# A change to a kernel

A Trainium2 kernel in Tile. Each change is traced through the code before it is run; then its result is given, and at the end why.

## The inputs

From the reference program:

~~~python
kernel_name = 'mk_adj_resnorm_d4_adj_128_71c0ae'
~~~

The reference program's inputs, by name, type and shape:

~~~text
x: float32 [16, 1024, 128]
adj: int32 [16, 1024, 1024]
L0_gnn_kernel_1: float32 [128, 256]
L0_gnn_bias_1: float32 [256]
L0_gnn_gamma_1: float32 [256]
L0_gnn_beta_1: float32 [256]
L0_gnn_kernel_2: float32 [256, 128]
L0_gnn_bias_2: float32 [128]
L0_gnn_gamma_2: float32 [128]
L0_gnn_beta_2: float32 [128]
L1_gnn_W: float32 [128, 128]
L1_gnn_b_W: float32 [128]
L1_gnn_a1: float32 [128]
L1_gnn_a2: float32 [128]
L1_gnn_b_a: float32 []
L2_gnn_a_0: float32 [128]
L2_gnn_a_1: float32 [128]
L2_gnn_a_2: float32 [128]
L2_gnn_a_3: float32 [128]
L3_gnn_a_0: float32 [128, 1]
L3_gnn_a_1: float32 [128, 1]
L3_gnn_a_2: float32 [128, 1]
L3_gnn_a_3: float32 [128, 1]
~~~

## The kernel

This version passes the check below. Parts that the changes do not touch are left out, as marked.

~~~python
from contextlib import ExitStack
import concourse.bass as bass
import concourse.tile as tile
from concourse import mybir
from concourse.masks import make_identity
from concourse._compat import with_exitstack
F32 = mybir.dt.float32
I32 = mybir.dt.int32
U8 = mybir.dt.uint8
AF = mybir.ActivationFunctionType
ALU = mybir.AluOpType
AX = mybir.AxisListType
PSUM = bass.MemoryType.PSUM
P = 128
BN_EPS = 0.001
LN_EPS = 1e-5
SLOPE = 0.2
NEG0 = -1e30
NEG = -9e15 / SLOPE
V_BIAS1, V_GAMMA1, V_BETA1, V_BIAS2, V_GAMMA2, V_BETA2, V_BW, V_A1, V_A2, V_L2, V_L3 = (
    0, 2, 4, 6, 7, 8, 9, 10, 11, 12, 16)
N_VECS = 20
BF16 = mybir.dt.bfloat16
F8 = mybir.dt.float8e4
U32 = mybir.dt.uint32
TINY = 2.0 ** -9
SHIFT = 40.0
LOW, HIGH = 1e-26, 1e36
# ... lines 29 to 42 left out
):
    nc = tc.nc
    B, N, D = x.shape
    assert D == P and N % 512 == 0
    C = N // P
    H = N // 512
    G = C // 4
    const = ctx.enter_context(tc.tile_pool(name="const", bufs=1))
    state = ctx.enter_context(tc.tile_pool(name="state", bufs=1))
    small = ctx.enter_context(tc.tile_pool(name="small", bufs=4))
    ps_big = ctx.enter_context(tc.tile_pool(name="ps_big", bufs=2, space=PSUM))
    ps_tr = ctx.enter_context(tc.tile_pool(name="ps_tr", bufs=2, space=PSUM))
    ps_acc = ctx.enter_context(tc.tile_pool(name="ps_acc", bufs=2, space=PSUM))
    ident = const.tile([P, P], F32, name="ident")
    make_identity(nc, ident)
    vec = const.tile([P, N_VECS], F32, name="vec")
    nc.sync.dma_start(vec, vecs)
    k1_sb = const.tile([P, 2 * D], F32, name="k1_sb")
    nc.sync.dma_start(k1_sb, k1)
    k2_sb = const.tile([P, 2, D], F32, name="k2_sb")
    nc.sync.dma_start(k2_sb, k2.rearrange("(h p) d -> p h d", p=P))
    w1_sb = const.tile([P, D], F32, name="w1_sb")
    nc.sync.dma_start(w1_sb, w1)
    bw_row = const.tile([P, D], F32, name="bw_row")
    nc.sync.dma_start(bw_row, b_w.to_broadcast([P, D]))
    ba_col = const.tile([P, 1], F32, name="ba_col")
    nc.sync.dma_start(ba_col, b_a.to_broadcast([P, 1]))
    a1_rep = const.tile([P, P], F32, name="a1_rep")
    nc.vector.tensor_copy(a1_rep, vec[:, V_A1:V_A1 + 1].to_broadcast([P, P]))
    neg_half = const.tile([P, C], F32, name="neg_half")
    nc.vector.memset(neg_half, -0.5)
    negm = const.tile([P, B * C], F32, name="negm")
    rsum = const.tile([P, B * C], F32, name="rsum")
    stats1 = const.tile([P, 2, B * H, 6], F32, name="stats1")
    stats2 = const.tile([P, B * H, 6], F32, name="stats2")
    hid = [state.tile([P, N], F32, name=f"hid{b}") for b in range(B)]
    def rsqrt(dst, var, eps, n):
        t = small.tile([P, C], F32, name="rs_t")
        nc.gpsimd.tensor_scalar(t[:, :n], var, eps, 1.0, ALU.add, ALU.mult)
        nc.gpsimd.tensor_tensor(dst, t[:, :n], neg_half[:, :n], ALU.pow)
    def transpose_to(dst, src):
        for g in range(G):
            pt = ps_tr.tile([P, 4, P], F32, name="pt")
            for k in range(4):
                c = 4 * g + k
                nc.tensor.transpose(pt[:, k, :], src[:, c * P:(c + 1) * P], ident)
            nc.scalar.copy(dst[:, 4 * g:4 * g + 4, :], pt)
    def batch_norm_affine(scale, shift, stats, bias, gamma, beta):
        mv = small.tile([P, 2], F32, name="bn_mv")
        nc.vector.bn_aggr(mv, stats)
        rstd = small.tile([P, 1], F32, name="bn_rstd")
        rsqrt(rstd, mv[:, 1:2], BN_EPS, 1)
        nc.vector.tensor_mul(scale, rstd, gamma)
        mean = small.tile([P, 1], F32, name="bn_mean")
        nc.vector.tensor_add(mean, mv[:, 0:1], bias)
        off = small.tile([P, 1], F32, name="bn_off")
        nc.vector.tensor_sub(off, bias, mean)
        nc.vector.scalar_tensor_tensor(shift, off, scale, beta, ALU.mult, ALU.add)
    with tc.tile_pool(name="l0", bufs=3) as l0, tc.tile_pool(name="wn", bufs=2) as wnp:
        def masked_logits(b, c, with_max):
            at = l0.tile([P, N], I32, name="at", bufs=4)
            nc.sync.dma_start(at, adjt[b, c * P:(c + 1) * P, :])
            pen = l0.tile([P, N], F32, name="pen", bufs=2)
            nc.vector.tensor_scalar(pen, at, 0.0, NEG0, ALU.is_equal, ALU.mult)
            lg = l0.tile([P, N], F32, name="lg")
            nc.vector.tensor_tensor(lg, at, pen, ALU.add)
            if with_max is not None:
                nc.vector.tensor_reduce(with_max, lg, AX.X, ALU.max)
            return lg
        for b in range(B):
            xn = l0.tile([P, C, D], F32, name="xn", bufs=2)
            nc.sync.dma_start(xn, x[b].rearrange("(c p) d -> p c d", p=P))
            for h in range(H):
                wn = wnp.tile([P, C, 512], F32, name="wn")
                for q in range(4):
                    c = 4 * h + q
                    col = b * C + c
                    mx = small.tile([P, 1], F32, name="mx")
                    lg = masked_logits(b, c, mx)
                    nc.vector.tensor_scalar(negm[:, col:col + 1], mx, -1.0, None, ALU.mult)
                    sm = small.tile([P, 1], F32, name="sm")
                    nc.scalar.activation(lg, lg, AF.Exp, bias=negm[:, col:col + 1], accum_out=sm)
                    rs = small.tile([P, 1], F32, name="rs")
# ... lines 126 to 130 left out
                pz = ps_acc.tile([P, 512], F32, name="pacc")
# ... lines 132 to 135 left out
                pr = ps_big.tile([P, 2, 512], F32, name="pbig")
# ... lines 137 to 140 left out
        scale1 = const.tile([P, 2], F32, name="scale1")
        shift1 = const.tile([P, 2], F32, name="shift1")
# ... lines 143 to 147 left out
        for b in range(B):
            rbn = l0.tile([P, 2, N], F32, name="rbn", bufs=2)
            for h in range(H):
                cols = slice(h * 512, (h + 1) * 512)
                pr = ps_big.tile([P, 2, 512], F32, name="pbig")
# ... lines 153 to 157 left out
            vn = l0.tile([P, C, D], F32, name="vn", bufs=2)
            for g in range(G):
                pv = ps_tr.tile([P, 4, P], F32, name="pt")
# ... lines 161 to 169 left out
            pp = [ps_acc.tile([P, 512], F32, name="pacc") for _ in range(H)]
# ... lines 171 to 181 left out
    zero = const.tile([P, 1], F32, name="zero")
    nc.vector.memset(zero, 0.0)
    scale2 = const.tile([P, 1], F32, name="scale2")
    shift2 = const.tile([P, 1], F32, name="shift2")
    batch_norm_affine(scale2, shift2, stats2.rearrange("p n k -> p (n k)"), zero,
                      vec[:, V_GAMMA2:V_GAMMA2 + 1], vec[:, V_BETA2:V_BETA2 + 1])
    loads = ctx.enter_context(tc.tile_pool(name="loads", bufs=2))
    masks = ctx.enter_context(tc.tile_pool(name="masks", bufs=C))
    rows = ctx.enter_context(tc.tile_pool(name="rows", bufs=2))
    work = ctx.enter_context(tc.tile_pool(name="work", bufs=1))
    class Norm:
        def __init__(self):
            self.res = rows.tile([P, C, D], F32, name="res", bufs=1)
            self.mv = small.tile([P, C, 2], F32, name="ln_mv", bufs=2)
        def collect(self, c):
            st = small.tile([P, 6], F32, name="ln_st")
            nc.vector.bn_stats(st, self.res[:, c, :])
            nc.vector.bn_aggr(self.mv[:, c, :], st)
        def apply(self):
            rstd = small.tile([P, C], F32, name="ln_rstd", bufs=2)
            rsqrt(rstd, self.mv[:, :, 1], LN_EPS, C)
            y = rows.tile([P, C, D], F32, name="xl")
            for c in range(C):
                nc.vector.tensor_scalar(y[:, c, :], self.res[:, c, :], self.mv[:, c, 0:1],
                                        rstd[:, c:c + 1], ALU.subtract, ALU.mult)
            return y
    def residual_of_transposed(src, xin):
        norm = Norm()
        for g in range(G):
            pt = ps_tr.tile([P, 4, P], F32, name="pt")
            for k in range(4):
                c = 4 * g + k
                nc.tensor.transpose(pt[:, k, :], src[:, c * P:(c + 1) * P], ident)
            nc.vector.tensor_add(norm.res[:, 4 * g:4 * g + 4, :], pt, xin[:, 4 * g:4 * g + 4, :])
            for k in range(4):
                norm.collect(4 * g + k)
        return norm.apply()
    def transposed(xl):
        xt = work.tile([P, N], F32, name="xt")
        transpose_to(xt.rearrange("p (c d) -> p c d", d=P), xl.rearrange("p c d -> p (c d)"))
        return xt
    def attention_layer(b, xin):
        xt = transposed(xin)
        ph = ps_big.tile([P, N], F32, name="pbig")
# ... lines 226 to 228 left out
        ht = work.tile([P, N], F32, name="ht")
        nc.scalar.activation(ht, ph, AF.Identity, bias=vec[:, V_BW:V_BW + 1])
        ps1 = ps_big.tile([P, N], F32, name="pbig")
# ... lines 232 to 234 left out
        s1 = work.tile([P, N], F32, name="s1")
        nc.scalar.copy(s1, ps1)
        ps2 = ps_tr.tile([P, 4, P], F32, name="pt")
# ... lines 238 to 240 left out
        s2 = small.tile([P, C], F32, name="s2", bufs=2)
        nc.vector.tensor_scalar(s2, ps2[:, 0, :C], ba_col, None, ALU.add)
        hn = work.tile([P, C, D], F32, name="hn")
        phn = ps_big.tile([P, C, D], F32, name="pbig")
# ... lines 245 to 247 left out
        po = [ps_acc.tile([P, 512], F32, name="pacc") for _ in range(H)]
        for c in range(C):
            at = loads.tile([P, N], I32, name="adjt", bufs=3)
            nc.sync.dma_start(at, adjt[b, c * P:(c + 1) * P, :])
            pen = work.tile([P, N], F32, name="penalty", bufs=2)
            nc.vector.tensor_scalar(pen, at, 0.0, NEG, ALU.is_le, ALU.mult)
            e = work.tile([P, N], F32, name="e", bufs=3)
            nc.vector.scalar_tensor_tensor(e, s1, s2[:, c:c + 1], pen, ALU.add, ALU.add)
            nc.vector.scalar_tensor_tensor(e, e, SLOPE, e, ALU.mult, ALU.max)
            nm = small.tile([P, 1], F32, name="nm")
            nc.vector.tensor_reduce(nm, e, AX.X, ALU.max, negate=True)
            sm = small.tile([P, 1], F32, name="sm")
            nc.scalar.activation(e, e, AF.Exp, bias=nm, accum_out=sm)
            rs = small.tile([P, 1], F32, name="rs")
            nc.vector.reciprocal(rs, sm)
            hs = work.tile([P, D], F32, name="hs", bufs=2)
# ... lines 264 to 267 left out
        ot = work.tile([P, N], F32, name="ht")
# ... lines 269 to 271 left out
    def relation_masks(b):
        ms = []
        for c in range(C):
            an = loads.tile([P, N], I32, name="adjn")
            nc.sync.dma_start(an, adj[b, c * P:(c + 1) * P, :])
            m = masks.tile([P, 4, N], U8, name="mask")
            for k in range(4):
                nc.vector.tensor_scalar(m[:, k, :], an, float(k + 1), None, ALU.is_equal)
            ms.append(m)
        return ms
    def relation_layer(xin, ms, v0):
        xt = transposed(xin)
        hw = []
        for k in range(4):
            t = work.tile([P, N], F32, name="hw", bufs=4)
# ... lines 287 to 289 left out
        def weights(c):
            e = work.tile([P, N], F32, name="e", bufs=3)
            nc.gpsimd.memset(e, NEG)
            for k in range(4):
                ps = ps_big.tile([P, N], F32, name="pbig")
# ... lines 295 to 300 left out
            nm = small.tile([P, 1], F32, name="nm")
            nc.vector.tensor_reduce(nm, e, AX.X, ALU.max, negate=True)
            sm = small.tile([P, 1], F32, name="sm")
            nc.scalar.activation(e, e, AF.Exp, bias=nm, accum_out=sm)
            rs = small.tile([P, 1], F32, name="rs")
            nc.vector.reciprocal(rs, sm)
            return e, rs
        def combine(c, e, rs):
            et = work.tile([P, C, P], F32, name="et", bufs=2)
            transpose_to(et, e)
            po = ps_acc.tile([P, 512], F32, name="pacc")
            for m in range(C):
                nc.tensor.matmul(po[:, :D], et[:, m, :], xin[:, m, :], start=(m == 0),
                                 stop=(m == C - 1))
            nc.vector.scalar_tensor_tensor(norm.res[:, c, :], po[:, :D], rs, xin[:, c, :],
                                           ALU.mult, ALU.add)
            norm.collect(c)
        last = None
# ... lines 319 to 325 left out
    for b in range(B):
        x0 = loads.tile([P, C, D], F32, name="x0")
        nc.sync.dma_start(x0, x[b].rearrange("(c p) d -> p c d", p=P))
        nc.scalar.activation(hid[b], hid[b], AF.Identity, bias=shift2, scale=scale2)
        xl = residual_of_transposed(hid[b], x0)
        xl = attention_layer(b, xl)
        ms = relation_masks(b)
        xl = relation_layer(xl, ms, V_L2)
        xl = relation_layer(xl, ms, V_L3)
        nc.gpsimd.dma_start(out[b].rearrange("(c p) d -> p c d", p=P), xl)
@with_exitstack
def fast_path(ctx, tc, x, adj, adjt, k1, k2, w1, vecs, b_w, b_a, out, bad):
    nc = tc.nc
    B, N, D = x.shape
    C = N // P
    H = N // 512
    G = C // 4
    const = ctx.enter_context(tc.tile_pool(name="fconst", bufs=1))
    small = ctx.enter_context(tc.tile_pool(name="fsmall", bufs=4))
    dram = ctx.enter_context(tc.tile_pool(name="fdram", bufs=1, space=bass.MemoryType.DRAM))
    ps_big = ctx.enter_context(tc.tile_pool(name="fps_big", bufs=2, space=PSUM))
    ps_tr = ctx.enter_context(tc.tile_pool(name="fps_tr", bufs=2, space=PSUM))
    ps_acc = ctx.enter_context(tc.tile_pool(name="fps_acc", bufs=2, space=PSUM))
    ident = const.tile([P, P], F32, name="f_ident")
    make_identity(nc, ident)
    vec = const.tile([P, N_VECS], F32, name="f_vec")
    nc.sync.dma_start(vec, vecs)
    k1_sb = const.tile([P, 2 * D], F32, name="f_k1")
    nc.sync.dma_start(k1_sb, k1)
    k2_sb = const.tile([P, 2, D], F32, name="f_k2")
    nc.sync.dma_start(k2_sb, k2.rearrange("(h p) d -> p h d", p=P))
    w1a = const.tile([P, D + 1], F32, name="f_w1a")
    nc.sync.dma_start(w1a[:, :D], w1)
    bw_row = const.tile([P, D], F32, name="f_bw_row")
    nc.sync.dma_start(bw_row, b_w.to_broadcast([P, D]))
    ba_col = const.tile([P, 1], F32, name="f_ba_col")
    nc.sync.dma_start(ba_col, b_a.to_broadcast([P, 1]))
    neg_half = const.tile([P, C], F32, name="f_neg_half")
    nc.vector.memset(neg_half, -0.5)
    neg_shift = const.tile([P, 1], F32, name="f_neg_shift")
    nc.vector.memset(neg_shift, -SHIFT)
    sq_bias = const.tile([P, 1], F32, name="f_sq_bias")
    nc.vector.memset(sq_bias, -0.5)
    rsum = const.tile([P, B * C], F32, name="f_rsum")
    stats1 = const.tile([P, 2, B * H, 6], F32, name="f_stats1")
    stats2 = const.tile([P, B * H, 6], F32, name="f_stats2")
    sums = const.tile([P, 3, B * C], F32, name="f_sums")
    squares = const.tile([P, B, C], F32, name="f_squares")
    people = dram.tile([B, P, N], F32, name="f_people")
    def rsqrt(dst, var, eps, n):
        t = small.tile([P, C], F32, name="f_rs_t")
        nc.gpsimd.tensor_scalar(t[:, :n], var, eps, 1.0, ALU.add, ALU.mult)
        nc.gpsimd.tensor_tensor(dst, t[:, :n], neg_half[:, :n], ALU.pow)
    def batch_norm_affine(scale, shift, stats, gamma, beta):
        mv = small.tile([P, 2], F32, name="f_bn_mv")
        nc.vector.bn_aggr(mv, stats)
        rstd = small.tile([P, 1], F32, name="f_bn_rstd")
        rsqrt(rstd, mv[:, 1:2], BN_EPS, 1)
        nc.vector.tensor_mul(scale, rstd, gamma)
        off = small.tile([P, 1], F32, name="f_bn_off")
        nc.vector.tensor_mul(off, mv[:, 0:1], scale)
        nc.vector.tensor_sub(shift, beta, off)
    def split3(dst, src, pool):
        rest = pool.tile([P, C, D], F32, name="f_rest")
        nc.scalar.copy(dst[:, :, 0:D], src)
        nc.vector.tensor_sub(rest, src, dst[:, :, 0:D])
        nc.scalar.copy(dst[:, :, D:2 * D], rest)
        nc.vector.tensor_sub(dst[:, :, 2 * D:3 * D], rest, dst[:, :, D:2 * D])
    def load_adj(dst, src, b):
        for q in range(0, C, 2):
            nc.sync.dma_start(dst[:, q:q + 2, :],
                              src[b, q * P:(q + 2) * P, :].rearrange("(c p) n -> p c n", p=P))
    with tc.tile_pool(name="f_l0", bufs=2) as l0, tc.tile_pool(name="f_zt", bufs=1) as ztp:
        zts = [ztp.tile([P, N], F32, name=f"f_zt{b}") for b in range(B)]
        for b in range(B):
            at = l0.tile([P, C, N], I32, name="f_at")
            load_adj(at, adj, b)
            xn = l0.tile([P, C, D], F32, name="f_xn")
            nc.sync.dma_start(xn, x[b].rearrange("(c p) d -> p c d", p=P))
            xs = l0.tile([P, C, 3 * D + 4], BF16, name="f_xs")
            split3(xs, xn, l0)
            nc.gpsimd.memset(xs[:, :, 3 * D:], 1.0)
            a8 = at.bitcast(F8)
            zr = l0.tile([P, C, D], F32, name="f_zr")
            cnt = small.tile([P, C], F32, name="f_cnt")
            for c in range(C):
                junk = l0.tile([P, N], BF16, name="f_junk", bufs=1)
                nc.scalar.activation(junk, at[:, c, :], AF.Square, bias=sq_bias,
                                     accum_out=squares[:, b, c:c + 1])
                pz = ps_acc.tile([P, 512], F32, name="f_pacc")
                for j in range(C):
                    nc.tensor.matmul(pz[:, :3 * D + 1], a8[:, j, c * 512:(c + 1) * 512:4],
                                     xs[:, j, :3 * D + 1], start=(j == 0), stop=(j == C - 1))
                nc.vector.tensor_reduce(
                    zr[:, c, :], pz[:, :3 * D].rearrange("p (k d) -> p d k", k=3), AX.X, ALU.add)
                nc.scalar.copy(cnt[:, c:c + 1], pz[:, 3 * D:3 * D + 1])
            rs = rsum[:, b * C:(b + 1) * C]
            nc.vector.tensor_scalar(cnt, cnt, TINY, None, ALU.max)
            nc.vector.reciprocal(rs, cnt)
            nc.vector.tensor_mul(zr, zr, rs[:, :, None].to_broadcast([P, C, D]))
            for g in range(G):
                pt = ps_tr.tile([P, 4, P], F32, name="f_pt")
                for k in range(4):
                    nc.tensor.transpose(pt[:, k, :], zr[:, 4 * g + k, :], ident)
                nc.scalar.copy(zts[b][:, g * 512:(g + 1) * 512], pt.rearrange("p k d -> p (k d)"))
            for h in range(H):
                pr = ps_big.tile([P, 2, 512], F32, name="f_pbig")
                for s in range(2):
                    nc.tensor.matmul(pr[:, s, :], k1_sb[:, s * P:(s + 1) * P],
                                     zts[b][:, h * 512:(h + 1) * 512], start=True, stop=True)
                    nc.vector.bn_stats(stats1[:, s, b * H + h, :], pr[:, s, :])
        scale1 = const.tile([P, 2], F32, name="f_scale1")
        shift1 = const.tile([P, 2], F32, name="f_shift1")
        pk = ps_tr.tile([P, 4, P], F32, name="f_pt")
        k1t = const.tile([P, 2, P], F32, name="f_k1t")
        for s in range(2):
            nc.tensor.transpose(pk[:, s, :], k1_sb[:, s * P:(s + 1) * P], ident)
        nc.scalar.copy(k1t, pk[:, 0:2, :])
        k2s = const.tile([P, 2, D], F32, name="f_k2s")
        sh_rep = const.tile([P, 2, P], F32, name="f_sh_rep")
        for s in range(2):
            batch_norm_affine(
                scale1[:, s:s + 1], shift1[:, s:s + 1], stats1[:, s].rearrange("p n k -> p (n k)"),
                vec[:, V_GAMMA1 + s:V_GAMMA1 + s + 1], vec[:, V_BETA1 + s:V_BETA1 + s + 1])
            nc.vector.tensor_scalar(k2s[:, s, :], k2_sb[:, s, :], scale1[:, s:s + 1], None, ALU.mult)
            nc.vector.tensor_copy(sh_rep[:, s, :], shift1[:, s:s + 1].to_broadcast([P, P]))
        pm = ps_acc.tile([P, 512], F32, name="f_pacc")
        m = const.tile([P, D], F32, name="f_m")
        for s in range(2):
            nc.tensor.matmul(pm[:, :D], k1t[:, s, :], k2s[:, s, :], start=(s == 0), stop=(s == 1))
        nc.scalar.copy(m, pm[:, :D])
        pc = ps_acc.tile([P, 512], F32, name="f_pacc")
        row = const.tile([P, D], F32, name="f_row")
        for s in range(2):
            nc.tensor.matmul(pc[:, :D], sh_rep[:, s, :], k2_sb[:, s, :], start=(s == 0), stop=(s == 1))
        nc.scalar.copy(row, pc[:, :D])
        for b in range(B):
            at = l0.tile([P, C, N], I32, name="f_at")
            load_adj(at, adjt, b)
            a8 = at.bitcast(F8)
            vn = l0.tile([P, C, D], F32, name="f_xn")
            for g in range(G):
                pv = ps_tr.tile([P, 4, P], F32, name="f_pt")
                for k in range(4):
                    c = 4 * g + k
                    nc.tensor.matmul(pv[:, k, :], zts[b][:, c * P:(c + 1) * P], m,
                                     start=True, stop=True)
                nc.vector.tensor_tensor(vn[:, 4 * g:4 * g + 4, :], pv,
                                        row[:, None, :].to_broadcast([P, 4, D]), ALU.add)
            nc.vector.tensor_mul(
                vn, vn, rsum[:, b * C:(b + 1) * C][:, :, None].to_broadcast([P, C, D]))
            vs = l0.tile([P, C, 3 * D + 4], BF16, name="f_xs")
            split3(vs, vn, l0)
            pp = ps_big.tile([P, H, 512], F32, name="f_pbig")
            for c in range(C):
                for k in range(3):
                    for h in range(H):
                        nc.tensor.matmul(pp[:, h, :], vs[:, c, k * D:(k + 1) * D],
                                         a8[:, c, h * 2048:(h + 1) * 2048:4],
                                         start=(c == 0 and k == 0), stop=(c == C - 1 and k == 2))
            po = l0.tile([P, N], F32, name="f_zr")
            nc.scalar.copy(po, pp.rearrange("p h n -> p (h n)"))
            for h in range(H):
                nc.vector.bn_stats(stats2[:, b * H + h, :], po[:, h * 512:(h + 1) * 512])
            nc.scalar.dma_start(people[b], po)
    scale2 = const.tile([P, 1], F32, name="f_scale2")
    shift2 = const.tile([P, 1], F32, name="f_shift2")
    batch_norm_affine(scale2, shift2, stats2.rearrange("p n k -> p (n k)"),
                      vec[:, V_GAMMA2:V_GAMMA2 + 1], vec[:, V_BETA2:V_BETA2 + 1])
    pw = ps_tr.tile([P, 4, P], F32, name="f_pt")
    nc.tensor.transpose(pw[:, 0, :], w1a[:, :D], ident)
    w1t = const.tile([P, P], F32, name="f_w1t")
    nc.scalar.copy(w1t, pw[:, 0, :])
    reps = const.tile([P, 2, P], F32, name="f_reps")
    nc.vector.tensor_copy(reps[:, 0, :], vec[:, V_A1:V_A1 + 1].to_broadcast([P, P]))
    nc.vector.tensor_copy(reps[:, 1, :], vec[:, V_BW:V_BW + 1].to_broadcast([P, P]))
    a12 = const.tile([P, 1], F32, name="f_a12")
    nc.vector.tensor_add(a12, vec[:, V_A1:V_A1 + 1], vec[:, V_A2:V_A2 + 1])
    pa = ps_acc.tile([P, 512], F32, name="f_pacc")
    nc.tensor.matmul(pa[:, 0:P], w1t, reps[:, 0, :], start=True, stop=True)
    wa1_rep = const.tile([P, P], F32, name="f_wa1_rep")
    nc.scalar.copy(wa1_rep, pa[:, 0:P])
    pb = ps_acc.tile([P, 512], F32, name="f_pacc")
    nc.tensor.matmul(pb[:, 0:1], w1t, vec[:, V_A2:V_A2 + 1], start=True, stop=True)
    nc.scalar.copy(w1a[:, D:D + 1], pb[:, 0:1])
    pd = ps_acc.tile([P, 512], F32, name="f_pacc")
    nc.tensor.matmul(pd[:, 0:1], reps[:, 1, :], a12, start=True, stop=True)
    k0 = const.tile([P, 1], F32, name="f_k0")
    nc.vector.tensor_tensor(k0, pd[:, 0:1], ba_col, ALU.add)
    nc.vector.tensor_scalar(k0, k0, -0.8, None, ALU.mult)
    loads = ctx.enter_context(tc.tile_pool(name="f_loads", bufs=1))
    rows = ctx.enter_context(tc.tile_pool(name="f_rows", bufs=1))
    work = ctx.enter_context(tc.tile_pool(name="f_work", bufs=2))
    mats = ctx.enter_context(tc.tile_pool(name="f_mats", bufs=2 * C))
    xls = [rows.tile([P, C, D + 1], F32, name=f"f_xl{i}") for i in range(4)]
    for t in xls:
        nc.gpsimd.memset(t[:, :, D:D + 1], 1.0)
    def adj_rows(b, c):
        at = loads.tile([P, N], I32, name="f_adjt", bufs=5)
        nc.sync.dma_start(at, adjt[b, c * P:(c + 1) * P, :])
        return at
    class Layer:
        def __init__(self, y):
            self.y = y
            self.res = work.tile([P, C, D], F32, name="f_res")
            self.mv = small.tile([P, C, 2], F32, name="f_ln_mv")
        def collect(self, c):
            st = small.tile([P, 6], F32, name="f_ln_st")
            nc.vector.bn_stats(st, self.res[:, c, :])
            nc.vector.bn_aggr(self.mv[:, c, :], st)
        def norm(self, g):
            four = slice(4 * g, 4 * g + 4)
            rstd = small.tile([P, 4], F32, name="f_ln_rstd")
            rsqrt(rstd, self.mv[:, four, 1], LN_EPS, 4)
            off = small.tile([P, 4], F32, name="f_ln_off")
            nc.vector.scalar_tensor_tensor(off, self.mv[:, four, 0], -1.0, rstd, ALU.mult, ALU.mult)
            for k in range(4):
                c = 4 * g + k
                nc.scalar.activation(self.y[:, c, :D], self.res[:, c, :], AF.Identity,
                                     bias=off[:, k:k + 1], scale=rstd[:, k:k + 1])
    def transposed(xt, xl, g):
        pt = ps_tr.tile([P, 4, P], F32, name="f_pt")
        for k in range(4):
            nc.tensor.transpose(pt[:, k, :], xl[:, 4 * g + k, :D], ident)
        nc.scalar.copy(xt[:, g * 512:(g + 1) * 512], pt.rearrange("p k d -> p (k d)"))
    def first_norm(b, y):
        x0 = loads.tile([P, C, D], F32, name="f_x0")
        nc.sync.dma_start(x0, x[b].rearrange("(c p) d -> p c d", p=P))
        pt_sb = loads.tile([P, N], F32, name="f_pt_sb")
        nc.sync.dma_start(pt_sb, people[b])
        nc.scalar.activation(pt_sb, pt_sb, AF.Identity, bias=shift2, scale=scale2)
        layer = Layer(y)
        for g in range(G):
            four = slice(4 * g, 4 * g + 4)
            pt = ps_tr.tile([P, 4, P], F32, name="f_pt")
            for k in range(4):
                c = 4 * g + k
                nc.tensor.transpose(pt[:, k, :], pt_sb[:, c * P:(c + 1) * P], ident)
            nc.vector.tensor_add(layer.res[:, four, :], pt, x0[:, four, :])
            for k in range(4):
                layer.collect(4 * g + k)
            layer.norm(g)
            yield
    def attention_layer(b, xl, y):
        xt = work.tile([P, N], F32, name="f_xt")
        ps1 = ps_big.tile([P, N], F32, name="f_pbig")
        for g in range(G):
            transposed(xt, xl, g)
            cols = slice(g * 512, (g + 1) * 512)
            nc.tensor.matmul(ps1[:, cols], wa1_rep, xt[:, cols], start=True, stop=True)
        u = work.tile([P, N], F32, name="f_u", bufs=1)
        nc.scalar.activation(u, ps1, AF.Exp)
        u2 = work.tile([P, N], F32, name="f_u2", bufs=1)
        nc.scalar.activation(u2, ps1, AF.Exp, scale=SLOPE)
        yield
        hn = work.tile([P, C, D], F32, name="f_hn", bufs=1)
        r = small.tile([P, C], F32, name="f_r", bufs=2)
        for c0 in range(0, C, 3):
            n = min(3, C - c0)
            ph = ps_tr.tile([P, 4, P], F32, name="f_pt")
# ... lines 586 to 594 left out
        sm = small.tile([P, C], F32, name="f_sm", bufs=2)
        rs = sums[:, 0, b * C:(b + 1) * C]
        hs = work.tile([P, C, D], F32, name="f_hs", bufs=1)
        for c in range(C):
            t = work.tile([P, N], F32, name="f_t")
            nc.vector.scalar_tensor_tensor(t, u2, r[:, c:c + 1], u, ALU.mult, ALU.max)
            e = mats.tile([P, N], F32, name="f_mat")
# ... lines 602 to 610 left out
        layer = Layer(y)
        for c in range(C):
            po = ps_acc.tile([P, 512], F32, name="f_pacc")
# ... lines 614 to 622 left out
    def relation_layer(b, which, xl, a, y):
        xt = work.tile([P, N], F32, name="f_xt")
        hw = work.tile([P, N], F32, name="f_hw")
# ... lines 626 to 629 left out
        pm = []
        for c in range(C):
            ps = ps_big.tile([P, N], F32, name="f_pbig")
# ... lines 633 to 636 left out
            e1 = work.tile([P, N], F32, name="f_t")
            nc.scalar.activation(e1, ps, AF.Exp, bias=neg_shift)
            e2 = work.tile([P, N], F32, name="f_e2")
            nc.scalar.activation(e2, ps, AF.Exp, bias=neg_shift, scale=SLOPE)
            nc.vector.tensor_max(e1, e1, e2)
            m_c = mats.tile([P, N], F32, name="f_mat")
# ... lines 643 to 645 left out
        layer = Layer(y)
        rs = sums[:, which, b * C:(b + 1) * C]
        for c in range(C):
            po = ps_acc.tile([P, 512], F32, name="f_pacc")
# ... lines 650 to 659 left out
    def batch(b):
        ya, yb = xls[2 * (b % 2):2 * (b % 2) + 2]
        yield from first_norm(b, ya)
        yield from attention_layer(b, ya, yb)
        yield from relation_layer(b, 1, yb, vec[:, V_L2:V_L2 + 1], ya)
        yield from relation_layer(b, 2, ya, vec[:, V_L3:V_L3 + 1], yb)
        nc.gpsimd.dma_start(out[b].rearrange("(c p) d -> p c d", p=P), yb[:, :, :D])
    half = (2 + 2 + 2 * C + 2 * (1 + 2 * C)) // 2
    active, started, steps = [], 0, 0
    while active or started < B:
# ... lines 670 to 672 left out
        for g in list(active):
            if next(g, g) is g:
                active.remove(g)
        steps += 1
    n = 3 * B * C
    flat = sums.rearrange("p l n -> p (l n)")
    good = const.tile([P, 2, n], F32, name="f_good")
    nc.vector.tensor_scalar(good[:, 0, :], flat, 1 / HIGH, None, ALU.is_ge)
    nc.vector.tensor_scalar(good[:, 1, :], flat, 1 / LOW, None, ALU.is_le)
    binary = const.tile([P, B * C], F32, name="f_binary")
    nc.vector.tensor_scalar(binary, squares.rearrange("p b c -> p (b c)"), 0.25 * N, None, ALU.is_equal)
    worst = const.tile([P, 2], F32, name="f_worst")
    nc.vector.tensor_reduce(worst[:, 0:1], good.rearrange("p k n -> p (k n)"), AX.X, ALU.min)
    nc.vector.tensor_reduce(worst[:, 1:2], binary, AX.X, ALU.min)
    both = const.tile([P, 1], F32, name="f_both")
    nc.vector.tensor_mul(both, worst[:, 0:1], worst[:, 1:2])
    nc.vector.tensor_scalar(both, both, -1.0, 1.0, ALU.mult, ALU.add)
    ones = const.tile([P, 1], F32, name="f_ones")
    nc.vector.memset(ones, 1.0)
    pf = ps_acc.tile([P, 512], F32, name="f_pacc")
    nc.tensor.matmul(pf[0:1, 0:1], both, ones, start=True, stop=True)
    nc.vector.tensor_copy(bad, pf[0:1, 0:1])
def kernel_body(tc, x, adj, adjt, k1, k2, w1, vecs, b_w, b_a, out):
    nc = tc.nc
    args = (x, adj, adjt, k1, k2, w1, vecs, b_w, b_a, out)
    with tc.tile_pool(name="flag", bufs=1) as flag:
        bad = flag.tile([1, 1], I32, name="bad")
        fast_path(tc, *args, bad)
        seen = nc.values_load(bad[0:1, 0:1], min_val=0, max_val=P)
        with tc.If(seen > 0):
            general_path(tc, *args)
def kernel(x, adj, L0_gnn_kernel_1, L0_gnn_bias_1, L0_gnn_gamma_1, L0_gnn_beta_1, L0_gnn_kernel_2,
           L0_gnn_bias_2, L0_gnn_gamma_2, L0_gnn_beta_2, L1_gnn_W, L1_gnn_b_W, L1_gnn_a1, L1_gnn_a2,
           L1_gnn_b_a, L2_gnn_a_0, L2_gnn_a_1, L2_gnn_a_2, L2_gnn_a_3, L3_gnn_a_0, L3_gnn_a_1,
           L3_gnn_a_2, L3_gnn_a_3):
    import numpy as np
    import concourse.bacc as bacc
    from concourse.bass_utils import run_bass_kernel_spmd
# ... lines 711 to 714 left out
    adj = np.asarray(adj)
# ... lines 716 to 728 left out
    for name, a in laid.items():
        a = np.ascontiguousarray(a)
        arrays[f"in_{name}_dram"] = a
        args.append(nc.dram_tensor(f"in_{name}_dram", a.shape, mybir.dt.from_np(a.dtype),
                                   kind="ExternalInput").ap())
    args.append(nc.dram_tensor("out_0_dram", laid["x"].shape, F32, kind="ExternalOutput").ap())
# ... lines 735 to 739 left out
~~~

## The check

Each version is built for the chip and then run in the instruction-level simulator with its race detector on. The run must end, and the outputs must be finite and agree with the reference within bounds. A version can fail by a data race, a semaphore race, a deadlock, NaN or inf, wrong values, a read of memory that it has not written, or a refusal by the build. The simulator fills memory that was never written with NaN and refuses most reads of bytes that still belong to an earlier tile. Tile gives a tile its slot at its first write; tiles of one tag take their slots in the order in which the code first writes them, while other ready work may be reordered; a deadlock over slots is found when the kernel is built.

## Change 1, to the kernel above

~~~diff
--- before.py
+++ after.py
@@ -343,9 +343,6 @@
     const = ctx.enter_context(tc.tile_pool(name="fconst", bufs=1))
     small = ctx.enter_context(tc.tile_pool(name="fsmall", bufs=4))
     dram = ctx.enter_context(tc.tile_pool(name="fdram", bufs=1, space=bass.MemoryType.DRAM))
-    ps_big = ctx.enter_context(tc.tile_pool(name="fps_big", bufs=2, space=PSUM))
-    ps_tr = ctx.enter_context(tc.tile_pool(name="fps_tr", bufs=2, space=PSUM))
-    ps_acc = ctx.enter_context(tc.tile_pool(name="fps_acc", bufs=2, space=PSUM))
     ident = const.tile([P, P], F32, name="f_ident")
     make_identity(nc, ident)
     vec = const.tile([P, N_VECS], F32, name="f_vec")
@@ -366,9 +363,6 @@
     nc.vector.memset(neg_shift, -SHIFT)
     sq_bias = const.tile([P, 1], F32, name="f_sq_bias")
     nc.vector.memset(sq_bias, -0.5)
-    rsum = const.tile([P, B * C], F32, name="f_rsum")
-    stats1 = const.tile([P, 2, B * H, 6], F32, name="f_stats1")
-    stats2 = const.tile([P, B * H, 6], F32, name="f_stats2")
     sums = const.tile([P, 3, B * C], F32, name="f_sums")
     squares = const.tile([P, B, C], F32, name="f_squares")
     people = dram.tile([B, P, N], F32, name="f_people")
@@ -376,122 +370,180 @@
         t = small.tile([P, C], F32, name="f_rs_t")
         nc.gpsimd.tensor_scalar(t[:, :n], var, eps, 1.0, ALU.add, ALU.mult)
         nc.gpsimd.tensor_tensor(dst, t[:, :n], neg_half[:, :n], ALU.pow)
-    def batch_norm_affine(scale, shift, stats, gamma, beta):
-        mv = small.tile([P, 2], F32, name="f_bn_mv")
-        nc.vector.bn_aggr(mv, stats)
+    srow = const.tile([P, B * C], F32, name="f_srow")
+    ones = const.tile([P, P], F32, name="f_ones")
+    nc.vector.memset(ones, 1.0)
+    grams = const.tile([P, 2, D + 2], F32, name="f_grams")
+    with tc.tile_pool(name="f_l0", bufs=2) as l0, tc.tile_pool(name="f_l0c", bufs=1) as l0c, \
+            tc.tile_pool(name="f_l0p", bufs=6, space=PSUM) as l0p:
+        K = D + 2
+        xss, zss, zfs, yfs = [], [], [], []
+        for i in range(2):
+            xss.append(l0c.tile([P, C, 3, K], BF16, name=f"f_xs{i}"))
+            nc.gpsimd.memset(xss[i][:, :, :, D:], 0.0)
+            nc.gpsimd.memset(xss[i][:, :, 0, D:D + 1], 1.0)
+            zss.append(l0c.tile([P, C, 3, K], BF16, name=f"f_zs{i}"))
+            nc.gpsimd.memset(zss[i][:, :, :, D:], 0.0)
+            zfs.append(l0c.tile([P, C, K], F32, name=f"f_zf{i}"))
+            nc.gpsimd.memset(zfs[i][:, :, D:], 0.0)
+            nc.gpsimd.memset(zfs[i][:, :, D:D + 1], 1.0)
+            yfs.append(l0c.tile([P, C, K], F32, name=f"f_yf{i}"))
+            nc.gpsimd.memset(yfs[i][:, :, D:], 1.0)
+        pg = l0p.tile([P, 512], F32, name="f_pgram", bufs=1)
+        nothing = l0c.tile([P, 2 * K], BF16, name="f_nothing")
+        nc.gpsimd.memset(nothing, 0.0)
+        nc.tensor.matmul(pg[:, :2 * K], nothing[:, :P], nothing, start=True, stop=False)
+        def gram(which, t):
+            for c in range(C):
+                nc.tensor.matmul(pg[:, which * K:(which + 1) * K], t[:, c, :D], t[:, c, :],
+                                 start=False, stop=False)
+        def split3(dst, src, n):
+            rest = l0.tile([P, C, D + 1], F32, name="f_rest")
+            nc.scalar.copy(dst[:, :, 0, :n], src)
+            nc.vector.tensor_sub(rest[:, :, :n], src, dst[:, :, 0, :n])
+            nc.scalar.copy(dst[:, :, 1, :n], rest[:, :, :n])
+            nc.vector.tensor_sub(dst[:, :, 2, :n], rest[:, :, :n], dst[:, :, 1, :n])
+        def load_adj(src, b, name):
+            tiles = []
+            for q in range(0, C, 2):
+                t = l0.tile([P, 2, N], I32, name=name, bufs=6)
+                nc.sync.dma_start(t, src[b, q * P:(q + 2) * P, :].rearrange("(c p) n -> p c n", p=P))
+                tiles.append(t)
+            return tiles
+        def product(dst, tiles, moving):
+            for c in range(C):
+                pz = l0p.tile([P, 512], F32, name="f_pz")
+                for j in range(C):
+                    a8 = tiles[j // 2].bitcast(F8)
+                    nc.tensor.matmul(
+                        pz[:, :3 * K], a8[:, j % 2, c * 512:(c + 1) * 512:4],
+                        moving[:, j].rearrange("p k d -> p (k d)"), start=(j == 0), stop=(j == C - 1))
+                nc.vector.tensor_reduce(
+                    dst[:, c, :D + 1], pz[:, :3 * K].rearrange("p (k d) -> p d k", k=3)[:, :D + 1, :],
+                    AX.X, ALU.add)
+        def region(b):
+            at = load_adj(adj, b, "f_at")
+            xn = l0.tile([P, C, D], F32, name="f_xn")
+            nc.sync.dma_start(xn, x[b].rearrange("(c p) d -> p c d", p=P))
+            xs, zs, zf = xss[b % 2], zss[b % 2], zfs[b % 2]
+            split3(xs, xn, D)
+            zr = l0.tile([P, C, D + 1], F32, name="f_zr", bufs=1)
+            for c in range(C):
+                junk = l0.tile([P, N], BF16, name="f_junk", bufs=1)
+                nc.scalar.activation(junk, at[c // 2][:, c % 2, :], AF.Square, bias=sq_bias,
+                                     accum_out=squares[:, b, c:c + 1])
+            product(zr, at, xs)
+            cnt = small.tile([P, C], F32, name="f_cnt")
+            nc.vector.tensor_scalar(cnt, zr[:, :, D], TINY, None, ALU.max)
+            zw = l0.tile([P, C, D + 1], F32, name="f_zw", bufs=1)
+            rs = zw[:, :, D]
+            nc.vector.reciprocal(rs, cnt)
+            rsb = zw[:, :, D:D + 1].to_broadcast([P, C, D])
+            nc.vector.tensor_mul(zf[:, :, :D], zr[:, :, :D], rsb)
+            nc.vector.tensor_mul(zw[:, :, :D], zf[:, :, :D], rsb)
+            split3(zs, zw, D + 1)
+            return zf, zs
+        def spread(b, zf, zs):
+            tiles = load_adj(adjt, b, "f_att")
+            yf = yfs[b % 2]
+            product(yf, tiles, zs)
+            nc.gpsimd.tensor_copy(srow[:, b * C:(b + 1) * C], yf[:, :, D])
+            nc.scalar.dma_start(people[b].rearrange("p (c d) -> p c d", d=D), yf[:, :, :D])
+            gram(0, zf)
+            return yf
+        held, yf = None, None
+        for b in range(B + 1):
+            now = region(b) if b < B else None
+            if yf is not None:
+                gram(1, yf)
+            yf = spread(b - 1, *held) if b else None
+            held = now
+        gram(1, yf)
+        nc.tensor.matmul(pg[:, :2 * K], nothing[:, :P], nothing, start=False, stop=True)
+        nc.scalar.copy(grams, pg[:, :2 * K].rearrange("p (k d) -> p k d", k=2))
+    ps_big = ctx.enter_context(tc.tile_pool(name="fps_big", bufs=2, space=PSUM))
+    ps_tr = ctx.enter_context(tc.tile_pool(name="fps_tr", bufs=2, space=PSUM))
+    ps_acc = ctx.enter_context(tc.tile_pool(name="fps_acc", bufs=2, space=PSUM))
+    total = 1.0 / (B * N)
+    def affine(scale, shift, mean, square, gamma, beta):
+        var = small.tile([P, 1], F32, name="f_bn_var")
+        nc.vector.tensor_mul(var, mean, mean)
+        nc.vector.tensor_sub(var, square, var)
         rstd = small.tile([P, 1], F32, name="f_bn_rstd")
-        rsqrt(rstd, mv[:, 1:2], BN_EPS, 1)
+        rsqrt(rstd, var, BN_EPS, 1)
         nc.vector.tensor_mul(scale, rstd, gamma)
         off = small.tile([P, 1], F32, name="f_bn_off")
-        nc.vector.tensor_mul(off, mv[:, 0:1], scale)
+        nc.vector.tensor_mul(off, mean, scale)
         nc.vector.tensor_sub(shift, beta, off)
-    def split3(dst, src, pool):
-        rest = pool.tile([P, C, D], F32, name="f_rest")
-        nc.scalar.copy(dst[:, :, 0:D], src)
-        nc.vector.tensor_sub(rest, src, dst[:, :, 0:D])
-        nc.scalar.copy(dst[:, :, D:2 * D], rest)
-        nc.vector.tensor_sub(dst[:, :, 2 * D:3 * D], rest, dst[:, :, D:2 * D])
-    def load_adj(dst, src, b):
-        for q in range(0, C, 2):
-            nc.sync.dma_start(dst[:, q:q + 2, :],
-                              src[b, q * P:(q + 2) * P, :].rearrange("(c p) n -> p c n", p=P))
-    with tc.tile_pool(name="f_l0", bufs=2) as l0, tc.tile_pool(name="f_zt", bufs=1) as ztp:
-        zts = [ztp.tile([P, N], F32, name=f"f_zt{b}") for b in range(B)]
-        for b in range(B):
-            at = l0.tile([P, C, N], I32, name="f_at")
-            load_adj(at, adj, b)
-            xn = l0.tile([P, C, D], F32, name="f_xn")
-            nc.sync.dma_start(xn, x[b].rearrange("(c p) d -> p c d", p=P))
-            xs = l0.tile([P, C, 3 * D + 4], BF16, name="f_xs")
-            split3(xs, xn, l0)
-            nc.gpsimd.memset(xs[:, :, 3 * D:], 1.0)
-            a8 = at.bitcast(F8)
-            zr = l0.tile([P, C, D], F32, name="f_zr")
-            cnt = small.tile([P, C], F32, name="f_cnt")
-            for c in range(C):
-                junk = l0.tile([P, N], BF16, name="f_junk", bufs=1)
-                nc.scalar.activation(junk, at[:, c, :], AF.Square, bias=sq_bias,
-                                     accum_out=squares[:, b, c:c + 1])
-                pz = ps_acc.tile([P, 512], F32, name="f_pacc")
-                for j in range(C):
-                    nc.tensor.matmul(pz[:, :3 * D + 1], a8[:, j, c * 512:(c + 1) * 512:4],
-                                     xs[:, j, :3 * D + 1], start=(j == 0), stop=(j == C - 1))
-                nc.vector.tensor_reduce(
-                    zr[:, c, :], pz[:, :3 * D].rearrange("p (k d) -> p d k", k=3), AX.X, ALU.add)
-                nc.scalar.copy(cnt[:, c:c + 1], pz[:, 3 * D:3 * D + 1])
-            rs = rsum[:, b * C:(b + 1) * C]
-            nc.vector.tensor_scalar(cnt, cnt, TINY, None, ALU.max)
-            nc.vector.reciprocal(rs, cnt)
-            nc.vector.tensor_mul(zr, zr, rs[:, :, None].to_broadcast([P, C, D]))
-            for g in range(G):
-                pt = ps_tr.tile([P, 4, P], F32, name="f_pt")
-                for k in range(4):
-                    nc.tensor.transpose(pt[:, k, :], zr[:, 4 * g + k, :], ident)
-                nc.scalar.copy(zts[b][:, g * 512:(g + 1) * 512], pt.rearrange("p k d -> p (k d)"))
-            for h in range(H):
-                pr = ps_big.tile([P, 2, 512], F32, name="f_pbig")
-                for s in range(2):
-                    nc.tensor.matmul(pr[:, s, :], k1_sb[:, s * P:(s + 1) * P],
-                                     zts[b][:, h * 512:(h + 1) * 512], start=True, stop=True)
-                    nc.vector.bn_stats(stats1[:, s, b * H + h, :], pr[:, s, :])
-        scale1 = const.tile([P, 2], F32, name="f_scale1")
-        shift1 = const.tile([P, 2], F32, name="f_shift1")
-        pk = ps_tr.tile([P, 4, P], F32, name="f_pt")
-        k1t = const.tile([P, 2, P], F32, name="f_k1t")
-        for s in range(2):
-            nc.tensor.transpose(pk[:, s, :], k1_sb[:, s * P:(s + 1) * P], ident)
-        nc.scalar.copy(k1t, pk[:, 0:2, :])
-        k2s = const.tile([P, 2, D], F32, name="f_k2s")
-        sh_rep = const.tile([P, 2, P], F32, name="f_sh_rep")
-        for s in range(2):
-            batch_norm_affine(
-                scale1[:, s:s + 1], shift1[:, s:s + 1], stats1[:, s].rearrange("p n k -> p (n k)"),
-                vec[:, V_GAMMA1 + s:V_GAMMA1 + s + 1], vec[:, V_BETA1 + s:V_BETA1 + s + 1])
-            nc.vector.tensor_scalar(k2s[:, s, :], k2_sb[:, s, :], scale1[:, s:s + 1], None, ALU.mult)
-            nc.vector.tensor_copy(sh_rep[:, s, :], shift1[:, s:s + 1].to_broadcast([P, P]))
-        pm = ps_acc.tile([P, 512], F32, name="f_pacc")
-        m = const.tile([P, D], F32, name="f_m")
-        for s in range(2):
-            nc.tensor.matmul(pm[:, :D], k1t[:, s, :], k2s[:, s, :], start=(s == 0), stop=(s == 1))
-        nc.scalar.copy(m, pm[:, :D])
-        pc = ps_acc.tile([P, 512], F32, name="f_pacc")
-        row = const.tile([P, D], F32, name="f_row")
-        for s in range(2):
-            nc.tensor.matmul(pc[:, :D], sh_rep[:, s, :], k2_sb[:, s, :], start=(s == 0), stop=(s == 1))
-        nc.scalar.copy(row, pc[:, :D])
-        for b in range(B):
-            at = l0.tile([P, C, N], I32, name="f_at")
-            load_adj(at, adjt, b)
-            a8 = at.bitcast(F8)
-            vn = l0.tile([P, C, D], F32, name="f_xn")
-            for g in range(G):
-                pv = ps_tr.tile([P, 4, P], F32, name="f_pt")
-                for k in range(4):
-                    c = 4 * g + k
-                    nc.tensor.matmul(pv[:, k, :], zts[b][:, c * P:(c + 1) * P], m,
-                                     start=True, stop=True)
-                nc.vector.tensor_tensor(vn[:, 4 * g:4 * g + 4, :], pv,
-                                        row[:, None, :].to_broadcast([P, 4, D]), ALU.add)
-            nc.vector.tensor_mul(
-                vn, vn, rsum[:, b * C:(b + 1) * C][:, :, None].to_broadcast([P, C, D]))
-            vs = l0.tile([P, C, 3 * D + 4], BF16, name="f_xs")
-            split3(vs, vn, l0)
-            pp = ps_big.tile([P, H, 512], F32, name="f_pbig")
-            for c in range(C):
-                for k in range(3):
-                    for h in range(H):
-                        nc.tensor.matmul(pp[:, h, :], vs[:, c, k * D:(k + 1) * D],
-                                         a8[:, c, h * 2048:(h + 1) * 2048:4],
-                                         start=(c == 0 and k == 0), stop=(c == C - 1 and k == 2))
-            po = l0.tile([P, N], F32, name="f_zr")
-            nc.scalar.copy(po, pp.rearrange("p h n -> p (h n)"))
-            for h in range(H):
-                nc.vector.bn_stats(stats2[:, b * H + h, :], po[:, h * 512:(h + 1) * 512])
-            nc.scalar.dma_start(people[b], po)
+    def on_columns(name, *pairs):
+        pt = ps_acc.tile([P, 512], F32, name="f_pacc")
+        for i, (lhs, rhs) in enumerate(pairs):
+            nc.tensor.matmul(pt[:, 0:1], lhs, rhs, start=(i == 0), stop=(i == len(pairs) - 1))
+        dst = small.tile([P, 1], F32, name=name)
+        nc.vector.tensor_copy(dst, pt[:, 0:1])
+        return dst
+    def on_rows(name, col):
+        rep = small.tile([P, P], F32, name="f_rep")
+        nc.vector.tensor_copy(rep, col.to_broadcast([P, P]))
+        pt = ps_acc.tile([P, 512], F32, name="f_pacc")
+        nc.tensor.matmul(pt[:, :P], rep, ident, start=True, stop=True)
+        dst = const.tile([P, P], F32, name=name)
+        nc.scalar.copy(dst, pt[:, :P])
+        return dst
+    nc.vector.tensor_scalar(grams, grams, total, None, ALU.mult)
+    pt1 = ps_acc.tile([P, 512], F32, name="f_pacc")
+    nc.tensor.matmul(pt1[:, :2 * D], grams[:, 0, :D], k1_sb, start=True, stop=True)
+    kk = const.tile([P, 2 * D], F32, name="f_kk")
+    nc.vector.tensor_tensor(kk, pt1[:, :2 * D], k1_sb, ALU.mult)
+    k1t = const.tile([P, 2, P], F32, name="f_k1t")
+    pk = ps_tr.tile([P, 4, P], F32, name="f_pt")
+    for s in range(2):
+        nc.tensor.transpose(pk[:, s, :], k1_sb[:, s * P:(s + 1) * P], ident)
+    nc.scalar.copy(k1t, pk[:, 0:2, :])
+    scale1 = const.tile([P, 2], F32, name="f_scale1")
+    shift1 = const.tile([P, 2], F32, name="f_shift1")
+    k2s = const.tile([P, 2, D], F32, name="f_k2s")
+    for s in range(2):
+        half = slice(s * P, (s + 1) * P)
+        mean = on_columns("f_mean", (k1_sb[:, half], grams[:, 0, D:D + 1]))
+        square = on_columns("f_square", (kk[:, half], ones[:, 0:1]))
+        affine(scale1[:, s:s + 1], shift1[:, s:s + 1], mean, square,
+               vec[:, V_GAMMA1 + s:V_GAMMA1 + s + 1], vec[:, V_BETA1 + s:V_BETA1 + s + 1])
+        nc.vector.tensor_scalar(k2s[:, s, :], k2_sb[:, s, :], scale1[:, s:s + 1], None, ALU.mult)
+    pm = ps_acc.tile([P, 512], F32, name="f_pacc")
+    m = const.tile([P, D], F32, name="f_m")
+    for s in range(2):
+        nc.tensor.matmul(pm[:, :D], k1t[:, s, :], k2s[:, s, :], start=(s == 0), stop=(s == 1))
+    nc.scalar.copy(m, pm[:, :D])
+    row = on_columns("f_row", *((k2_sb[:, s, :], shift1[:, s:s + 1]) for s in range(2)))
+    s2 = small.tile([P, B * C], F32, name="f_s2", bufs=1)
+    ssum = small.tile([P, 2], F32, name="f_ssum")
+    nc.vector.tensor_mul(s2, srow, srow)
+    nc.vector.tensor_reduce(ssum[:, 0:1], srow, AX.X, ALU.add)
+    nc.vector.tensor_reduce(ssum[:, 1:2], s2, AX.X, ALU.add)
+    pss = ps_acc.tile([P, 512], F32, name="f_pacc")
+    nc.tensor.matmul(pss[:, 0:2], ones, ssum, start=True, stop=True)
+    sall = small.tile([P, 2], F32, name="f_sall")
+    nc.vector.tensor_scalar(sall, pss[:, 0:2], total, None, ALU.mult)
+    pt2 = ps_acc.tile([P, 512], F32, name="f_pacc")
+    nc.tensor.matmul(pt2[:, :D], grams[:, 1, :D], m, start=True, stop=True)
+    mm = const.tile([P, D], F32, name="f_mm")
+    nc.vector.tensor_tensor(mm, pt2[:, :D], m, ALU.mult)
+    mean = on_columns("f_mean", (m, grams[:, 1, D + 1:D + 2]))
+    cross = on_columns("f_cross", (m, grams[:, 1, D:D + 1]))
+    square = on_columns("f_square", (mm, ones[:, 0:1]))
+    nc.vector.scalar_tensor_tensor(mean, row, sall[:, 0:1], mean, ALU.mult, ALU.add)
+    nc.vector.tensor_scalar(cross, cross, 2.0, None, ALU.mult)
+    nc.vector.scalar_tensor_tensor(cross, row, sall[:, 1:2], cross, ALU.mult, ALU.add)
+    nc.vector.scalar_tensor_tensor(square, row, cross, square, ALU.mult, ALU.add)
     scale2 = const.tile([P, 1], F32, name="f_scale2")
     shift2 = const.tile([P, 1], F32, name="f_shift2")
-    batch_norm_affine(scale2, shift2, stats2.rearrange("p n k -> p (n k)"),
-                      vec[:, V_GAMMA2:V_GAMMA2 + 1], vec[:, V_BETA2:V_BETA2 + 1])
+    affine(scale2, shift2, mean, square, vec[:, V_GAMMA2:V_GAMMA2 + 1], vec[:, V_BETA2:V_BETA2 + 1])
+    nc.vector.tensor_mul(row, row, scale2)
+    scale2_rows = on_rows("f_scale2_rows", scale2)
+    shift2_rows = on_rows("f_shift2_rows", shift2)
+    row_rows = on_rows("f_row_rows", row)
+    nc.vector.tensor_mul(m, m, scale2_rows)
     pw = ps_tr.tile([P, 4, P], F32, name="f_pt")
     nc.tensor.transpose(pw[:, 0, :], w1a[:, :D], ident)
     w1t = const.tile([P, P], F32, name="f_w1t")
@@ -551,17 +603,24 @@
     def first_norm(b, y):
         x0 = loads.tile([P, C, D], F32, name="f_x0")
         nc.sync.dma_start(x0, x[b].rearrange("(c p) d -> p c d", p=P))
-        pt_sb = loads.tile([P, N], F32, name="f_pt_sb")
-        nc.sync.dma_start(pt_sb, people[b])
-        nc.scalar.activation(pt_sb, pt_sb, AF.Identity, bias=shift2, scale=scale2)
+        yn = loads.tile([P, C, D], F32, name="f_yn")
+        nc.sync.dma_start(yn, people[b].rearrange("p (c d) -> p c d", d=D))
+        base = loads.tile([P, C, D], F32, name="f_base")
+        nc.gpsimd.tensor_tensor(
+            base, srow[:, b * C:(b + 1) * C][:, :, None].to_broadcast([P, C, D]),
+            row_rows[:, None, :].to_broadcast([P, C, D]), ALU.mult)
+        nc.gpsimd.tensor_tensor(base, base, shift2_rows[:, None, :].to_broadcast([P, C, D]), ALU.add)
+        nc.gpsimd.tensor_tensor(base, base, x0, ALU.add)
+        yt = work.tile([P, N], F32, name="f_xt")
         layer = Layer(y)
         for g in range(G):
             four = slice(4 * g, 4 * g + 4)
+            transposed(yt, yn, g)
             pt = ps_tr.tile([P, 4, P], F32, name="f_pt")
             for k in range(4):
                 c = 4 * g + k
-                nc.tensor.transpose(pt[:, k, :], pt_sb[:, c * P:(c + 1) * P], ident)
-            nc.vector.tensor_add(layer.res[:, four, :], pt, x0[:, four, :])
+                nc.tensor.matmul(pt[:, k, :], yt[:, c * P:(c + 1) * P], m, start=True, stop=True)
+            nc.vector.tensor_add(layer.res[:, four, :], pt, base[:, four, :])
             for k in range(4):
                 layer.collect(4 * g + k)
             layer.norm(g)
@@ -687,10 +746,8 @@
     both = const.tile([P, 1], F32, name="f_both")
     nc.vector.tensor_mul(both, worst[:, 0:1], worst[:, 1:2])
     nc.vector.tensor_scalar(both, both, -1.0, 1.0, ALU.mult, ALU.add)
-    ones = const.tile([P, 1], F32, name="f_ones")
-    nc.vector.memset(ones, 1.0)
     pf = ps_acc.tile([P, 512], F32, name="f_pacc")
-    nc.tensor.matmul(pf[0:1, 0:1], both, ones, start=True, stop=True)
+    nc.tensor.matmul(pf[0:1, 0:1], both, ones[:, 0:1], start=True, stop=True)
     nc.vector.tensor_copy(bad, pf[0:1, 0:1])
 def kernel_body(tc, x, adj, adjt, k1, k2, w1, vecs, b_w, b_a, out):
     nc = tc.nc
~~~

### Trace

**Step 1, the hunks in order.**
- Hunk 1 removes the three PSUM pools from the top. They are reopened after the first phase.
- Hunk 2 removes `rsum`, `stats1` and `stats2`.
- Hunk 3 rewrites layer 0.
  - It adds `srow`, `ones` [P,P] and `grams` [P,2,130].
  - It adds pools `f_l0`, `f_l0c` and `f_l0p`, with tags `f_at`, `f_att`, `f_pz` and `f_pgram`, and persistent `xss`, `zss`, `zfs` and `yfs`.
  - Batch-norm moments now come from Gram matrices. `m`, `row`, `scale2` and `shift2` are formed, along with row-replicated copies.
- Hunk 4: `first_norm` loads `yn`, builds `base` on GpSimd, takes an `f_xt` slot for `yt`, and multiplies by `m`.
- Hunk 5: `ones` is taken from above, as `ones[:, 0:1]`.

**Step 2, PSUM space and shapes.** `f_pgram` has one buffer and `f_pz` six, so 7 of 8 banks are used. `3 * K` = 390 fp32 fits 512, and `2 * K` = 260 fits one bank. After the `with` closes, for N = 1024, `f_pbig` takes 2×2 banks, `f_pt` 2 and `f_pacc` 2: eight. The new pools open only after that close, so both sets never coexist.

**Step 3, who writes each column of the moving operand?**
- `xss[i]` gets zeros in columns 128 and 129 of all three parts, then 1.0 at `[:, :, 0, D:D+1]`. `split3(xs, xn, D)` fills 0..127 of all three.
- `zss[i]` gets zeros in 128 and 129, and `split3(zs, zw, D + 1)` fills 0..128.
- `moving[:, j]` therefore reads 390 written values. `rest[:, :, :n]` is written before each read with the same `n`.
- `zw[:, :, :D]` comes from the multiply and `zw[:, :, D]` from the reciprocal, so no NaN-filled byte is read.

**Step 4, the products.**
- For c=0, j=0 the weights are `tiles[0]` row 0, bytes 0:512:4: 128 low bytes. For j=5 they are `tiles[2]` row 1. For c=7, j=7 they are `tiles[3]` row 1, bytes 3584:4096, the end of the 4096-byte row.
- A byte of 1 as fp8e4 is 2^-9, which is `TINY`.
- The output at block c is the sum over rows of adj[row, n]·x[row]. This is the old `pz`.
- Old layer two put the adjacency in the moving operand and got [D, N]. The new code has it stationary and gets [n, d], the same sum transposed.
- `rs` is 512/count, and the second product's 2^-9 cancels the 512.
- The reduce reads "p d k" cut to 129 rows and writes `dst[:, c, :D + 1]`, so the shapes agree.

**Step 5, is the algebra equal?** The old code computed v = (mᵀz + row)·rs and then a sum over neighbours. With y = Σ adj·z·rs and s = Σ adj·rs, the result is mᵀy + row·s. Column 128 of `yf` holds s, because column 128 of `zw` is rs. `srow` copies it. The identity is exact.

**Step 6, accumulation in `pg`.**
- The first matmul is zero × zero with `start=True` over 260 columns on 128 partitions. By the Trainium skill's PSUM page this clears the bank's bits and then sets them over the written columns.
- Each later `gram` matmul has `start=False` and adds: columns 0..129 for which=0, 130..259 for which=1. None starts a second group in that bank, because every `f_pz` start lands in a different bank.
- A final zero matmul has `stop=True`, and only then does ScalarE read. No other engine touches the bank earlier.
- The mixed operand dtypes are per instruction: both are bf16 for `nothing`, both fp32 for `t`.

**Step 7, the outer loop.**
- b=0: region(0); `yf` is None and `b` is 0, so there is no spread.
- b=1: region(1), then spread(0), which uses `zss[0]`, `zfs[0]` and `yfs[0]` and adds gram(0).
- b=2: region(2) rewrites `xss[0]`, `zfs[0]` and `zss[0]` after spread(0)'s reads in program order. Then gram(1, yf of 0), then spread(1).
- b=B: no region; gram(1, yf of B-2), then spread(B-1). The last `gram(1, yf)` closes batch B-1.
- Each batch enters each Gram once. `yfs[0]` is next overwritten in spread(2) at b=3, after its gram at b=2. Tile orders these as tracked reads and writes.
- Could the tags deadlock? `f_at` takes C/2 = 4 tiles of 6 slots, all last read inside their own region. `f_att` is the same inside spread. `f_pz` is read right after its own group. No writer needs a release that comes later in program order.

**Step 8, moments.**
- `zf` column 128 is 1.0 and 129 is 0. `yf` column 129 stays 1.0, because the product overwrites only 0..128.
- mean1 = k1ᵀ·`grams[:, 0, D]`. square1 is the column sum of (G·k1)∘k1, and G is symmetric.
- For layer two, the mean adds row·E[s], and cross becomes 2mᵀE[ys] + row·E[s²]. square = row·cross + diag. All are scaled by 1/(B·N) once: `grams` in place and `sall` separately.
- Is cancellation in E[x²]−mean² harmful? It is fp32 throughout, and `BN_EPS` = 0.001 floors the result. The old bias cancels, as before. Only strongly offset data would hurt.

**Step 9, replication.** In `on_rows`, lhsT is rep[k,i] = col[k] and the right side is the identity, so out[i,j] = col[j]. `m` is scaled along its output axis only after `pt2`, `mean` and `cross` used the unscaled value. `row` likewise is scaled after the statistics. `small` tags without a `bufs=` of their own have four slots. `f_mean` takes three, `f_rep` three and `f_row` one, so none still live is recycled.

**Step 10, `first_norm`.**
- `people[b]` is written by the ScalarE queue as c-major D-wide blocks and read back with the same view. It is a Tile DRAM tile, so the read waits for completion.
- `transposed` gives [d, n]. The matmul with `yt[:, c * P:(c + 1) * P]` as weights gives [n, d_out], matching `base`.
- To build `base`, GpSimd reads only SBUF: `srow`, `row_rows`, `shift2_rows`, `x0` and `base` itself. VectorE's add has one PSUM input.
- Each GpSimd operation feeding the next works on the same partitions, and Tile supplies the waits.
- The closure name `m` is not rebound in the printed part of `fast_path`; lines 670 to 672 are unseen.

**Step 11, does `yt` starve `f_xt`?** It has two slots. `yt` lives over one yield between g=0 and g=1. The other batch may hold one `xt` in a relation layer. Within a batch, `yt` ends before attention takes its `xt`. `xls[2 * (b % 2)...]` is built for two batches, so likely at most two are meant to be live. Parts of `attention_layer` and `relation_layer` and the start condition are left out.

**Step 12, SBUF space.** For N = 1024:
- `f_l0` holds 98304 for the two adjacency tags, 8256 `f_rest`, 8192 `f_xn`, 8256 `f_zr` and `f_zw`, and 2048 junk: 125056 bytes.
- `f_l0c` holds 24960 + 16640 + 520 = 42120 bytes.
- The sum is 167176, about 163 KiB. The constants and small tiles add roughly 20 KiB, under about 208 KiB.
- The later phase grows by one 4 KiB tile plus a few KiB of constants. Its printed tiles come to about 190 KiB, and the left-out lines prevent a sure total.

**Step 13, weighing.** No printed line leads to a fault. The riskiest new access is the long-lived accumulation in `pg`. It is opened by the zero matmul with `start=True` over all 260 columns, and it has its own bank. What remains is space in the later phase and rounding of the one-pass variance. The forecast is a pass.

Verdict before the run: it passes the check (chance of passing: 84 in 100).

### Result

The version passed the check.

## Why change 1 passed

A near version read memory that it had not written, or went out of bounds:

~~~text
RuntimeError: Attempt to read data for sbuf tensor f_zs0_109 (id: 23) accessed memory that's partially uninitialized
~~~

From that version to this one:

~~~diff
--- before.py
+++ after.py
@@ -384,4 +384,5 @@
             nc.gpsimd.memset(xss[i][:, :, 0, D:D + 1], 1.0)
             zss.append(l0c.tile([P, C, 3, K], BF16, name=f"f_zs{i}"))
+            nc.gpsimd.memset(zss[i][:, :, :, D:], 0.0)
             zfs.append(l0c.tile([P, C, K], F32, name=f"f_zf{i}"))
             nc.gpsimd.memset(zfs[i][:, :, D:], 0.0)
@@ -393,8 +394,8 @@
         nc.gpsimd.memset(nothing, 0.0)
         nc.tensor.matmul(pg[:, :2 * K], nothing[:, :P], nothing, start=True, stop=False)
-        def gram(which, t, last):
+        def gram(which, t):
             for c in range(C):
                 nc.tensor.matmul(pg[:, which * K:(which + 1) * K], t[:, c, :D], t[:, c, :],
-                                 start=False, stop=last and c == C - 1)
+                                 start=False, stop=False)
         def split3(dst, src, n):
             rest = l0.tile([P, C, D + 1], F32, name="f_rest")
@@ -449,5 +450,5 @@
             nc.gpsimd.tensor_copy(srow[:, b * C:(b + 1) * C], yf[:, :, D])
             nc.scalar.dma_start(people[b].rearrange("p (c d) -> p c d", d=D), yf[:, :, :D])
-            gram(0, zf, b == B - 1)
+            gram(0, zf)
             return yf
         held, yf = None, None
@@ -455,8 +456,9 @@
             now = region(b) if b < B else None
             if yf is not None:
-                gram(1, yf, False)
+                gram(1, yf)
             yf = spread(b - 1, *held) if b else None
             held = now
-        gram(1, yf, True)
+        gram(1, yf)
+        nc.tensor.matmul(pg[:, :2 * K], nothing[:, :P], nothing, start=False, stop=True)
         nc.scalar.copy(grams, pg[:, :2 * K].rearrange("p (k d) -> p k d", k=2))
     ps_big = ctx.enter_context(tc.tile_pool(name="fps_big", bufs=2, space=PSUM))
~~~

The easiest break is column 129 of `zs`. `zss[i]` is `[P, C, 3, K]` with `K = D + 2`, which is 130 columns. `split3(zs, zw, D + 1)` writes only columns 0 to 128 of each of the three parts. `product` then takes `moving[:, j].rearrange("p k d -> p (k d)")`, all 3 × 130 = 390 columns, as the matmul's moving operand. Column 129 is therefore read in every part.

The line that keeps this right is `nc.gpsimd.memset(zss[i][:, :, :, D:], 0.0)`. It writes columns 128 and 129 of all three parts before the first batch. `split3` later overwrites 128 and leaves 129 at zero.

The near version lacks that line. Its message names `f_zs0_109` as "partially uninitialized", which fits exactly this column; the message does not name the column, so that is read from the code. The deciding rule is the checker's: no matmul may read bytes of its moving operand that were never written.

The values from column 129 go to PSUM columns 129, 259 and 389, and `[:, :D + 1, :]` drops them before the reduce. By the code, the near version's stale bytes would reach no output on a chip (not run).

The trace in hindsight. The forecast was right. Step 3 decided it: it says `zss[i]` "gets zeros in 128 and 129", that `split3` fills 0..128, and that the matmul reads 390 values. Recounted: 98304 + 8256 + 8192 + 8256 + 2048 = 125056 bytes, 24960 + 16640 + 520 = 42120, together 167176; PSUM is 7 banks, then 8.

Step 13 ranked the accumulation in `pg` as the riskiest access, while the near failure was in `zs`. The result settles, for the simulator and the test's inputs, the one-pass variance of step 8, the later phase's space in step 12 and the slots of step 11. Steps 11 and 12 rested partly on left-out lines.

To carry over. When a change pads an operand's last axis and a matmul reads it flattened, compare the columns that each writer fills with the full width read, even for columns whose product is dropped afterwards.
